# A change to a kernel

A Trainium2 kernel in raw Bass. Each change is traced through the code before it is run; then its result is given, and at the end why.

## The inputs

The reference program's inputs, by name, type and shape:

~~~text
x: float32 [3125, 128]
src: int32 [53125]
dst: int32 [53125]
edge_type_64: int32 [53125]
L0_gnn_W_self: float32 [128, 128]
L0_gnn_b_self: float32 [128]
L0_gnn_W_msg: float32 [128, 128]
L0_gnn_b_msg: float32 [128]
L0_gnn_rel_emb: float32 [64, 128]
L1_gnn_W1_l: float32 [128, 128]
L1_gnn_W1_r: float32 [128, 128]
L1_gnn_b1: float32 [128]
L1_gnn_W2_l: float32 [128, 128]
L1_gnn_W2_r: float32 [128, 128]
L1_gnn_b2: float32 [128]
~~~

## The kernel

This version passes the check below. Parts that the changes do not touch are left out, as marked.

~~~python
from contextlib import ExitStack
import math
import numpy as np
import concourse.bass as bass
from concourse import mybir
ALU = mybir.AluOpType
ACT = mybir.ActivationFunctionType
AX = mybir.AxisListType
F32 = mybir.dt.float32
F16 = mybir.dt.float16
I32 = mybir.dt.int32
P = 128
N = 3125
D = 128
E = 53125
RELATIONS = 64
REL_ROW = P - RELATIONS
GROUP = 4
PAIR = 2
PAIRS = GROUP // PAIR
TILES = 416
GROUPS = TILES // GROUP
FULL_TILES = E // P
REST = E - FULL_TILES * P
SLOTS = 2
RING = 2
BLOCKS = (N + P - 1) // P
TILE_W = 12
GROUP_W = 38
MOST_SHIFT = GROUP_W - TILE_W
HALVES = (slice(0, 13), slice(13, BLOCKS))
TILE_C = BLOCKS * TILE_W
TYPE_W = 19
TYPE_COL = (0, 5, 12, 19)
REL_C = (BLOCKS - 1 - HALVES[1].start) * GROUP_W
WIDTH = N + GROUP_W + 1
CHUNK = 512
CHUNKS = (N + CHUNK - 1) // CHUNK
LAST = N - CHUNK * (CHUNKS - 1)
SUB = CHUNK // P
ALL_CHUNKS = 3 * CHUNKS
SPLIT = 2048.0
SCALE = 256.0
LOADED = 2
NEXT = 4
LOW_AT, TYPE_AT, M_AT, WIN_AT = 0, P, 2 * P, 2 * P + TILE_C
HOT_C = WIN_AT + TYPE_W
LOW, TYPE, PLACED, OFFSET, FROM_BASE = range(5)
PART = 256
MARGIN = 22
EARLY_PARTS = 11
PACE = 8
READY = [math.ceil((PART * (h + 1) + MARGIN) * E / (N * P * GROUP)) for h in range(EARLY_PARTS)]
EARLY = EARLY_PARTS // 2
POSTED = EARLY - 1
DONE = [READY[2 * k + 1] + PACE for k in range(EARLY)]
X_PIECES = 5
X_PIECE = BLOCKS // X_PIECES
MOST_EDGES = 2048.0
MOST_VALUE = 60000.0
PEAKS = 10 + CHUNKS
EPS = 1e-5
NO_NODE = 4096
assert TYPE_COL[-1] + TYPE_W <= GROUP_W and GROUPS % (2 * NEXT) == 0
assert WIDTH % 2 == 0 and 13 * GROUP_W <= 512 and LAST <= P and CHUNKS == 7
assert N - (BLOCKS - 1) * P <= REL_ROW and X_PIECE * X_PIECES == BLOCKS
assert all(READY[h] + PACE < READY[h + 1] + 1 for h in range(EARLY_PARTS - 1))
assert READY[-1] + PACE < GROUPS and GROUPS % (4 * LOADED) == 0
def layer_of(q):
    return q // CHUNKS
def chunk_of(q):
    return q % CHUNKS
def nodes_of(q):
    return CHUNK if chunk_of(q) < CHUNKS - 1 else LAST
def tiles_of(q):
    return SUB if chunk_of(q) < CHUNKS - 1 else 1
def slot_of(q):
    return q % 2 if q >= EARLY else 0
def before(q):
    return q - 1 if q < EARLY else -1 if q == EARLY else q - 2
def summed_before(q):
    return q - 1 if q <= EARLY else -1 if q == EARLY + 1 else q - 2
def stored_in(slot):
    return 16 * ((CHUNKS + 1 - slot) // 2)
def normalised(q):
    return q if layer_of(q) == 0 else q - CHUNKS
def gnn_program(nc, x, src_t, dst_t, type_t, first_dst, rel_emb, w_msg, w_self, w1_l, w1_r,
                w2_l, w2_r, b_self, b_msg, b1, b2, x1_dram, h_dram, out):
    with ExitStack() as ctx:
        def sb(name, shape, dtype=F32):
            return ctx.enter_context(nc.sbuf_tensor(name, shape, dtype))
        def sem(name):
            return ctx.enter_context(nc.semaphore(name))
        A = sb("counts", [P, BLOCKS, WIDTH], F16)
        table0 = sb("table0", [P, BLOCKS, 2, D], F16)
        table1 = sb("table1", [P, BLOCKS, 2, D], F16)
        hot = sb("hot", [P, SLOTS, PAIRS, HOT_C, PAIR], F16)
        iota = sb("iota", [P, TILE_C, PAIR], F16)
        iota_type = sb("iota_type", [P, PAIRS, TYPE_W, PAIR], F16)
        edge = sb("edges", [P, 5, TILES], F16)
        next_node = sb("next_node", [P, GROUPS], F16)
        next_block = sb("next_block", [P, GROUPS], F16)
        next_hot = sb("next_hot", [P, 2, BLOCKS, NEXT], F16)
        base_i = sb("base", [P, GROUPS], I32)
        place_i = sb("place", [P, GROUPS, GROUP - 1], I32)
# ... lines 106 to 116 left out
        stats = sb("stats", [P, SUB, 6])
        moments = sb("moments", [P, SUB, 2])
        std = sb("std", [P, SUB])
        eps_col = sb("eps_col", [P, 1])
        peaks = sb("peaks", [P, PEAKS])
        limits = sb("limits", [P, PEAKS])
        over = sb("over", [P, PEAKS])
# ... lines 124 to 127 left out
            "p (b d) -> p b d", d=D)
        whole = A[:].rearrange("p b w -> p (b w)")
        lists = whole.bitcast(I32).rearrange("p (b w) -> p b w", b=BLOCKS)
        src_i, dst_i, type_i, block_i, first_i, start_i = (
            lists[:, block, WIDTH // 2 - TILES:WIDTH // 2] for block in range(6))
        later = hot[:].rearrange("p s h c t -> p (s h c t)").bitcast(F32)
        weights_later = later[:, 0:4 * D].rearrange("p (k d) -> p k d", d=D)
        sum_second = later[:, 4 * D:4 * D + CHUNK]
        new_second = later[:, 4 * D + CHUNK:4 * D + 2 * CHUNK]
        checks = later[:, 4 * D + 2 * CHUNK:4 * D + 2 * CHUNK + TILES]
        steps = later[:, 4 * D + 2 * CHUNK + TILES:4 * D + 2 * CHUNK + TILES + GROUPS]
        assert 4 * D + 2 * CHUNK + TILES + GROUPS <= SLOTS * HOT_C * GROUP // 2
        ident = new_first[:, 0:P]
        bias_in = scaled_flat[0:33].rearrange("p (k d) -> p k d", k=4)
        bias_rest = own_T[32:33, 0:3 * D].rearrange("p (k d) -> p k d", k=3)
        def by_tile(buffer):
            return buffer.rearrange("p (g t) -> p g t", t=GROUP)
        def sum_T(q):
            return (sum_first[:], sum_second)[slot_of(q)]
        def new(q):
            return (new_first[:], new_second)[slot_of(q)].rearrange("p (t d) -> p t d", d=D)
        scaled = scaled_flat[:].rearrange("p (t d) -> p t d", d=D)
        def rows(buffer, q):
            return buffer[0:LAST, 0, :] if tiles_of(q) == 1 else buffer
        def weight(layer, which):
# ... lines 153 to 156 left out
        def table_out(q):
            return (table1, table0)[layer_of(q)]
        def table_rows(table, q, part):
            first = chunk_of(q) * SUB
            if tiles_of(q) == 1:
                return table[0:LAST, first, part, :]
            return table[:, first:first + SUB, part, :]
        ps = ctx.enter_context(nc.psum_tensor("ps", [P, 8, 512], F32))
        DEG = 7
# ... lines 166 to 192 left out
        prep = sem("prep")
# ... lines 194 to 196 left out
        x_lo = sem("x_lo")
# ... lines 198 to 201 left out
        released = sem("released")
# ... lines 203 to 215 left out
        sigmoid_done = sem("sigmoid_done")
        ln_step = sem("ln_step")
        std_ready = sem("std_ready")
        rows_ready = sem("rows_ready")
        hi_ready = sem("hi_ready")
        lo_ready = sem("lo_ready")
        rows_stored = [sem(f"rows_stored{k}") for k in range(2)]
        check_step = sem("check_step")
# ... lines 224 to 226 left out
        flag_ready = sem("flag_ready")
        def wait_copied(eng, groups):
            for half in range(2):
                eng.wait_ge(copied[half], groups)
        free_words = whole.bitcast(F32)
        def placed(at, count, dtype=F32):
            piece = free_words[:, at:at + count]
            return (piece if dtype == F32 else piece.bitcast(dtype)), at + count
        g_iota, at = placed(0, N)
        g_hot, at = placed(at, N)
        g_mean_T, at = placed(at, N)
        g_rdeg, at = placed(at, N)
        g_rows_of_bias, at = placed(at, N)
        g_bias_rows = g_rows_of_bias[0:33]
        g_src, at = placed(at, TILES, I32)
        g_dst, at = placed(at, TILES, I32)
        g_type, at = placed(at, TILES, I32)
        g_dst_f, at = placed(at, TILES)
        g_index, at = placed(at, 2, I32)
        g_ones, at = placed(at, P)
        g_source, at = placed(at, D)
        g_relation, at = placed(at, D)
        g_own, at = placed(at, D)
        g_residual, at = placed(at, D)
        g_own_T, at = placed(at, P)
        g_mean_tile, at = placed(at, P)
        g_bias_tile, at = placed(at, P)
        g_sigmoid, at = placed(at, D)
        g_new, at = placed(at, D)
        g_stats, at = placed(at, 6)
        g_moments, at = placed(at, 2)
        g_std, at = placed(at, 1)
        g_flat, at = placed(at, 6 * D)
        g_weights = g_flat.rearrange("p (k d) -> p k d", k=6)
        g_flat, at = placed(at, 3 * D)
        g_bias_all = g_flat
        g_bias = g_flat[0:33].rearrange("p (k d) -> p k d", k=3)
        g_ident, at = placed(at, P)
        G_DENSE = slice(P, P + D)
        G_LOADS = 16 * (3 + 6 + 4)
# ... lines 267 to 420 left out
                    def dense(tile, size, layer=k - 1):
                        q = layer * BLOCKS + tile
                        hold(pe, gs_own, q * 32 + 32)
                        nc.tensor.transpose(ps[:, 7, 0:size], g_own[0:size],
                                            g_ident[0:size, 0:size]).then_inc(gs_turned, 1)
                        hold(pe, gs_own_T, q + 1)
                        to = ps[0:size, 7, G_DENSE]
                        keep = 33 if layer == 0 else 1
                        nc.tensor.matmul(to, g_mean_tile[:, 0:size],
                                         g_weights[:, 2 * layer, :], start=True, stop=False)
                        nc.tensor.matmul(to, g_own_T[:, 0:size], g_weights[:, 2 * layer + 1, :],
                                         start=False, stop=False)
                        nc.tensor.matmul(to, g_bias_tile[0:keep, 0:size],
                                         g_bias[0:keep, layer, :],
                                         start=False, stop=True).then_inc(gs_dense, 1)
# ... lines 436 to 495 left out
        block = ctx.enter_context(nc.Block())
# ... lines 497 to 531 left out
        def _(pool):
# ... lines 533 to 551 left out
            nc.gpsimd.memset(bias_sel[32:33, :], 1.0 / SPLIT).then_inc(constants, 1)
            nc.gpsimd.memset(rel_ones[REL_ROW:P, :], 1.0).then_inc(constants, 1)
            general_gpsimd(pool)
        @block.scalar
        def _(act):
            act.dma_start(first_i, first_dst.partition_broadcast(P)).then_inc(dst_in, 16)
            act.dma_start(type_i, type_t).then_inc(type_in, 16)
            def x_piece(piece):
                span = slice(piece * X_PIECE, (piece + 1) * X_PIECE)
                act.wait_ge(x_in[0], 16)
                if (piece + 1) * X_PIECE > BLOCKS // 2:
                    act.wait_ge(x_in[1], 48)
                nc.scalar.activation(table0[:, span, 0, :], stage_x[:, span], ACT.Copy,
                                     scale=SCALE).then_inc(x_hi, 1)
            def lead(q):
                nodes = nodes_of(q)
                act.wait_ge(agg_done, q + 1)
                if before(q) >= 0:
                    act.wait_ge(messages_done, before(q) + 1)
                if q == EARLY:
                    wait_copied(act, GROUPS)
                nc.scalar.activation(sum_T(q)[:, 0:nodes], ps[:, sums_bank(q), 0:nodes],
                                     ACT.Copy, scale=1.0 / SCALE).then_inc(sum_ready, 1)
            def turn_out(q):
                nodes = nodes_of(q)
                act.wait_ge(turned, q + 1)
                if q:
                    act.wait_ge(dense_done, q)
                else:
                    act.wait_ge(weights_ready, 3)
                nc.scalar.copy(own_T[:, 0:nodes], ps[:, turn_bank(q), 0:nodes]
                               ).then_inc(own_ready, 1)
            def scale(q):
                part = min(P, nodes_of(q))
                act.wait_ge(messages_done, q + 1)
                act.wait_ge(rdeg_ready, min(q, CHUNKS - 1) + 1)
                if q and layer_of(q - 1) == 1:
                    act.wait_ge(rows_ready, q)
                elif q:
                    act.wait_ge(y_ready, q)
                else:
                    act.wait_ge(weights_ready, 3)
                for t in range(tiles_of(q)):
                    tile = chunk_of(q) * SUB + t
                    last = nc.scalar.activation(
                        scaled[0:part, t], ps[0:part, messages_bank(q), t * D:(t + 1) * D],
                        ACT.Copy, scale=rdeg[0:part, tile:tile + 1])
                last.then_inc(messages_scaled, 1)
            def root(q):
                part = min(P, nodes_of(q))
                act.wait_ge(ln_step, 3 * normalised(q) + 2)
                if q:
                    act.wait_ge(rows_ready, q)
                nc.scalar.activation(std[0:part, 0:tiles_of(q)],
                                     moments[0:part, 0:tiles_of(q), 1],
                                     ACT.Sqrt, bias=eps_col[0:part]).then_inc(std_ready, 1)
            def gate(q):
                act.wait_ge(y_ready, q + 1)
                nc.scalar.activation(rows(scaled, q), rows(new(q), q), ACT.Sigmoid
                                     ).then_inc(sigmoid_done, 1)
            def high(q):
                act.wait_ge(rows_ready, q + 1)
                nc.scalar.activation(table_rows(table_out(q), q, 0), rows(new(q), q), ACT.Copy,
                                     scale=SCALE).then_inc(hi_ready, 1)
            act.wait_ge(base_ready, 1)
            for group in range(GROUPS):
# ... lines 618 to 628 left out
                if group < X_PIECES:
                    x_piece(group)
                for k in range(EARLY):
                    behind = group - DONE[k]
                    if behind == 1:
                        lead(k)
                    elif behind == 2:
                        turn_out(k)
                    elif behind == 8:
                        scale(k)
                    elif behind == 14:
                        root(k)
                    elif behind == 18:
                        high(k)
            for q in range(EARLY, ALL_CHUNKS):
                opens = chunk_of(q) == 0
# ... lines 645 to 662 left out
        @block.tensor
        def _(pe):
            def row(tile, at, width):
                return hot[:, tile // GROUP % SLOTS, tile % GROUP // PAIR, at:at + width,
                           tile % PAIR]
            def blocks_of(tile, half):
                return row(tile, M_AT, TILE_C).rearrange("p (b w) -> p b w", w=TILE_W)[
                    :, HALVES[half], :]
            def count(group, places):
                at = [slice(0, TILE_W)] + [bass.ds(value, TILE_W) for value in places]
                tiles = [GROUP * group + t for t in range(GROUP)]
                then, ends = group + 1, group == GROUPS - 1
                def blocks(half, t):
                    return nc.tensor.matmul(
                        window(group, half)[:, :, at[t]], row(tiles[t], LOW_AT, P),
# ... lines 678 to 710 left out
            def aggregate(q, blocks, first=0, width=None):
                table, nodes = table_in(q), nodes_of(q)
                width = width or nodes
                at = chunk_of(q) * CHUNK + first
                for b in blocks:
                    if q >= CHUNKS and chunk_of(q) == 0 and b % SUB == 0:
                        pe.wait_ge(lo_ready, (layer_of(q) - 1) * CHUNKS + b // SUB + 1)
                    if b == first == 0 and summed_before(q) >= 0:
                        pe.wait_ge(sum_ready, summed_before(q) + 1)
                    for part in range(2):
                        last = nc.tensor.matmul(
                            ps[:, sums_bank(q), first:first + width], table[:, b, part, :],
                            A[:, b, at:at + width], start=b == part == 0,
                            stop=b + 1 == BLOCKS and part == 1, skip_group_check=True)
                    if b + 1 == BLOCKS and first + width == nodes:
                        last.then_inc(agg_done, 1)
            def turn(q):
                if q:
                    pe.wait_ge(own_ready, q)
                else:
                    pe.wait_ge(weights_ready, 3)
                if q and turn_bank(q) == messages_bank(q - 1):
                    pe.wait_ge(messages_scaled, q)
                for t in range(tiles_of(q)):
                    size = min(P, nodes_of(q))
                    for part in range(2):
                        last = nc.tensor.matmul(
                            ps[:, turn_bank(q), t * P:t * P + size],
                            table_in(q)[:, chunk_of(q) * SUB + t, part, :], ident_h[:, 0:size],
                            start=part == 0, stop=part == 1, skip_group_check=True)
                last.then_inc(turned, 1)
            def count_degrees(q):
                if q:
                    pe.wait_ge(rdeg_ready, q)
                for t in range(tiles_of(q)):
                    size, tile = min(P, nodes_of(q)), q * SUB + t
                    last = nc.tensor.matmul(
                        ps[0:size, DEG, tile:tile + 1],
                        A[:, BLOCKS - 1, tile * P:tile * P + size], rel_ones[:, 0:1],
                        start=True, stop=True)
                last.then_inc(deg_done, 1)
            def dense(q, tiles):
# ... lines 753 to 780 left out
                if t + 1 == tiles_of(q):
                    last.then_inc(dense_done, 1)
            def all_tiles(q):
                return range(tiles_of(q))
            def parts(group):
                for h in range(EARLY_PARTS):
                    since = group - (READY[h] + 1)
                    if 0 <= since < PACE:
                        blocks = range(BLOCKS * since // PACE, BLOCKS * (since + 1) // PACE)
                        return h, blocks
                return None, ()
            pe.wait_ge(cleared, 1)
            pe.wait_ge(place_ready, 1)
            for group in range(GROUPS):
# ... lines 795 to 798 left out
                        skip_runtime_bounds_check_because="they have been clipped")[1]
                mine = group % LOADED * (GROUP - 1)
                count(group, places[mine:mine + GROUP - 1])
                part, blocks = parts(group)
                if part is not None:
                    if 0 in blocks:
                        wait_copied(pe, READY[part])
                        pe.wait_ge(x_lo, X_PIECES)
                    aggregate(part // 2, blocks, part % 2 * PART, PART)
                for k in range(EARLY):
                    behind = group - DONE[k]
                    if behind == 0:
                        turn(k)
                        count_degrees(k)
                    elif 3 <= behind < 3 + SUB:
                        dense(k, [behind - 3])
            wait_copied(pe, GROUPS)
            aggregate(EARLY, range(BLOCKS), PART, PART)
            turn(EARLY)
# ... lines 818 to 839 left out
        def _(dve):
            nc.vector.memset(stage_x[32:REL_ROW, BLOCKS - 1, :], 0.0).then_inc(pads_zero, 1)
            nc.vector.memset(next_node[:, GROUPS - 1:GROUPS], 0.0)
            nc.vector.memset(next_block[:, GROUPS - 1:GROUPS], 0.0)
            for slot in range(SLOTS):
                nc.vector.memset(hot[:, slot, :, TYPE_AT:TYPE_AT + P - RELATIONS, :], 0.0)
            for bank in range(2 * RING):
                last = nc.vector.memset(ps[:, bank, :], 0.0)
            last.then_inc(cleared, 1)
            early = GROUPS - 1
            def of_groups(count=GROUP):
                return base_i[:].unsqueeze(2).to_broadcast([P, GROUPS, count])
            dve.wait_ge(dst_in, 32)
            nc.vector.memset(first_i[:, 0:1], 0).then_inc(prep, 1)
            dve.wait_ge(prep, 1)
            nc.vector.tensor_scalar(base_i[:], by_tile(first_i)[:, :, 0], 0, N - 1, ALU.max,
                                    ALU.min).then_inc(base_ready, 1)
            dve.wait_ge(base_ready, 1)
            nc.vector.scalar_tensor_tensor(by_tile(start_i), of_groups(), float(MOST_SHIFT),
                                           by_tile(first_i), ALU.add, ALU.min).then_inc(prep, 1)
            nc.vector.tensor_tensor(by_tile(edge[:, FROM_BASE, :]), by_tile(dst_i), of_groups(),
                                    ALU.subtract).then_inc(prep, 1)
            dve.wait_ge(prep, 2)
            nc.vector.tensor_tensor(by_tile(start_i), by_tile(start_i), of_groups(), ALU.max
                                    ).then_inc(prep, 1)
            nc.vector.tensor_tensor(next_node[:, 0:early], by_tile(dst_i)[:, 0:early, GROUP - 1],
                                    base_i[:, 1:GROUPS], ALU.is_equal).then_inc(prep, 1)
            dve.wait_ge(prep, 4)
            nc.vector.tensor_tensor(edge[:, OFFSET, :], dst_i, start_i, ALU.subtract
                                    ).then_inc(prep, 1)
            nc.vector.tensor_tensor(place_i[:], by_tile(start_i)[:, :, 1:GROUP],
                                    of_groups(GROUP - 1), ALU.subtract
                                    ).then_inc(place_ready, 1)
            dve.wait_ge(src_in, 16)
            nc.vector.tensor_scalar(block_i, src_i, P.bit_length() - 1, None,
                                    ALU.arith_shift_right).then_inc(prep, 1)
            dve.wait_ge(prep, 7)
            nc.vector.scalar_tensor_tensor(edge[:, PLACED, :], block_i, float(TILE_W),
                                           edge[:, OFFSET, :], ALU.mult, ALU.add
                                           ).then_inc(prep, 1)
            nc.vector.scalar_tensor_tensor(edge[:, LOW, :], block_i, -float(P), src_i,
                                           ALU.mult, ALU.add).then_inc(prep, 1)
            nc.vector.scalar_tensor_tensor(next_block[:, 0:early],
                                           by_tile(block_i)[:, 0:early, GROUP - 1], float(P),
                                           next_node[:, 0:early], ALU.add, ALU.mult
                                           ).then_inc(prep, 1)
            dve.wait_ge(type_in, 16)
            nc.vector.tensor_scalar(edge[:, TYPE, :], type_i, 0, RELATIONS - 1, ALU.max, ALU.min
                                    ).then_inc(prep, 1)
            dve.wait_ge(prep, 11)
            dve.wait_ge(constants, 5)
            def one_hots(group):
                slot = group % SLOTS
                if group >= SLOTS:
                    dve.wait_ge(released, group - SLOTS + 1)
                if group % NEXT == 0:
                    nc.vector.tensor_tensor(
                        next_hot[:, group // NEXT % 2],
                        iota[:, P:P + BLOCKS, 0:1].to_broadcast([P, BLOCKS, NEXT]),
                        next_block[:, group:group + NEXT].unsqueeze(1).to_broadcast(
                            [P, BLOCKS, NEXT]), ALU.is_equal)
                for kind, at, width, numbers in (
                        (LOW, LOW_AT, P, None), (TYPE, TYPE_AT + REL_ROW, RELATIONS, None),
                        (PLACED, M_AT, TILE_C, None), (FROM_BASE, WIN_AT, TYPE_W, iota_type[:])):
                    if numbers is None:
                        numbers = iota[:, 0:width, :].unsqueeze(1).to_broadcast(
                            [P, PAIRS, width, PAIR])
                    last = nc.vector.tensor_tensor(
                        hot[:, slot, :, at:at + width, :], numbers,
                        edge[:, kind, group * GROUP:(group + 1) * GROUP].rearrange(
                            "p (h t) -> p h t", t=PAIR).unsqueeze(2).to_broadcast(
                            [P, PAIRS, width, PAIR]), ALU.is_equal)
                last.then_inc(v_hot, 1)
            def x_piece(piece):
                span = slice(piece * X_PIECE, (piece + 1) * X_PIECE)
                dve.wait_ge(x_hi, piece + 1)
                nc.vector.scalar_tensor_tensor(
                    table0[:, span, 1, :], stage_x[:, span], SCALE, table0[:, span, 0, :],
                    ALU.mult, ALU.subtract).then_inc(x_lo, 1)
            def constant(step):
                if step == 0:
# ... lines 921 to 959 left out
            CONSTANTS = 6
            def degrees(k):
                tiles = slice(k * SUB, k * SUB + tiles_of(k))
                part = min(P, nodes_of(k))
                dve.wait_ge(deg_done, k + 1)
                dve.wait_ge(deg_step, 2 * k + 1)
                nc.vector.tensor_copy(degree[0:part, tiles], ps[0:part, DEG, tiles]
                                      ).then_inc(deg_step, 1)
                dve.wait_ge(deg_step, 2 * k + 2)
                nc.vector.tensor_scalar(rdeg[:, tiles], degree[:, tiles], 1.0, None, ALU.max
                                        ).then_inc(deg_step, 1)
                dve.wait_ge(deg_step, 2 * k + 3)
                nc.vector.reciprocal(rdeg[:, tiles], rdeg[:, tiles]).then_inc(rdeg_ready, 1)
            def add_up(q):
# ... lines 974 to 981 left out
                nc.vector.tensor_tensor(rows(new(q), q), dense_rows(q), rows(scaled, q), ALU.add
                                        ).then_inc(y_ready, 1)
            def measure(q):
                size = min(P, nodes_of(q))
                dve.wait_ge(y_ready, q + 1)
                for t in range(tiles_of(q)):
                    last = nc.vector.bn_stats(stats[0:size, t], new(q)[0:size, t])
                last.then_inc(ln_step, 1)
            def combine(q):
                size = min(P, nodes_of(q))
                dve.wait_ge(ln_step, 3 * normalised(q) + 1)
                if q:
                    dve.wait_ge(rows_ready, q)
                for t in range(tiles_of(q)):
                    last = nc.vector.bn_aggr(moments[0:size, t], stats[0:size, t])
                last.then_inc(ln_step, 1)
            def invert(q):
                n, size = normalised(q), min(P, nodes_of(q))
                dve.wait_ge(std_ready, n + 1)
                nc.vector.reciprocal(std[0:size, 0:tiles_of(q)], std[0:size, 0:tiles_of(q)]
                                     ).then_inc(ln_step, 1)
            def normalise(q, tiles):
                n, size = normalised(q), min(P, nodes_of(q))
                dve.wait_ge(ln_step, 3 * n + 3)
                for t in tiles:
                    last = nc.vector.tensor_scalar(
                        new(q)[0:size, t], new(q)[0:size, t], moments[0:size, t, 0:1],
                        std[0:size, t:t + 1], ALU.subtract, ALU.mult)
                if t + 1 == tiles_of(q):
                    last.then_inc(rows_ready, 1)
            def swish(q):
                dve.wait_ge(sigmoid_done, chunk_of(q) + 1)
                nc.vector.tensor_tensor(rows(new(q), q), rows(new(q), q), rows(scaled, q),
                                        ALU.mult).then_inc(rows_ready, 1)
            def peak(q):
                dve.wait_ge(rows_ready, q + 1)
                size, at = min(P, nodes_of(q)), 10 + chunk_of(q)
                nc.vector.tensor_reduce(peaks[0:size, at:at + 1], new(q)[0:size, 0:tiles_of(q)],
                                        AX.XY, ALU.max, apply_absolute_value=True
                                        ).then_inc(check_step, 1)
            def low(q):
                dve.wait_ge(hi_ready, q + 1)
                dve.wait_ge(rows_ready, q + 1)
                nc.vector.scalar_tensor_tensor(
                    table_rows(table_out(q), q, 1), rows(new(q), q), SCALE,
                    table_rows(table_out(q), q, 0), ALU.mult, ALU.subtract
                ).then_inc(lo_ready, 1)
            def check_edges():
                within = by_tile(checks)
                from_base = by_tile(edge[:, FROM_BASE, :])
                floors = checks[:, 0:GROUPS]
                wait_copied(dve, GROUPS)
                nc.vector.memset(checks[:, FULL_TILES:TILES], 0.0).then_inc(check_step, 1)
                nc.vector.tensor_tensor(steps[:, 0:early], base_i[:, 1:GROUPS],
                                        base_i[:, 0:early], ALU.subtract).then_inc(check_step, 1)
                dve.wait_ge(check_step, 2)
                nc.vector.tensor_scalar(checks[:, 0:FULL_TILES], edge[:, OFFSET, 0:FULL_TILES],
                                        -(TILE_W - 1) / 2, None, ALU.add)
                nc.vector.tensor_scalar(checks[0:REST, FULL_TILES:TILES],
                                        edge[0:REST, OFFSET, FULL_TILES:TILES],
                                        -(TILE_W - 1) / 2, None, ALU.add).then_inc(check_step, 1)
                dve.wait_ge(check_step, 3)
                nc.vector.tensor_reduce(peaks[:, 0:1], checks, AX.X, ALU.max,
                                        apply_absolute_value=True).then_inc(check_step, 1)
# ... lines 1046 to 1051 left out
                nc.vector.tensor_scalar(within[0:REST, early:GROUPS, GROUP - 1],
                                        from_base[0:REST, early:GROUPS, GROUP - 1],
                                        middle, None, ALU.add).then_inc(check_step, 1)
                dve.wait_ge(check_step, 5)
                nc.vector.tensor_reduce(peaks[:, 9:10], checks, AX.X, ALU.max,
# ... lines 1057 to 1089 left out
                nc.vector.tensor_scalar(
                    peaks[:, 6:7], base_i[:, GROUPS - 1:GROUPS], -1.0, float(N - TILE_W),
                    ALU.mult, ALU.add).then_inc(check_step, 1)
                dve.wait_ge(check_step, 17)
                nc.vector.tensor_reduce(peaks[:, 5:6], floors, AX.X, ALU.max
# ... lines 1095 to 1100 left out
            CHECKS = 20
            for group in range(GROUPS):
                one_hots(group)
                if 3 <= group < 3 + X_PIECES:
                    x_piece(group - 3)
                if group == 3 + X_PIECES:
                    dve.wait_ge(x_lo, X_PIECES)
                    nc.vector.memset(table1[REL_ROW:P, BLOCKS - 1], 0.0)
                if 0 <= group - (4 + X_PIECES) < CONSTANTS:
                    constant(group - (4 + X_PIECES))
                for k in range(EARLY):
                    behind = group - DONE[k]
                    if behind == 4:
                        degrees(k)
                    elif behind == 11:
                        add_up(k)
                    elif behind == 12:
                        measure(k)
                    elif behind == 13:
                        combine(k)
                    elif behind == 17:
                        invert(k)
                    elif 18 <= behind < 18 + SUB // 2:
                        normalise(k, range(2 * (behind - 18), 2 * (behind - 17)))
                    elif behind == 22:
                        low(k)
            for q in range(EARLY - 1, ALL_CHUNKS):
                if EARLY <= q < CHUNKS:
                    degrees(q)
                if q == CHUNKS:
# ... lines 1131 to 1161 left out
def kernel(**inputs):
# ... lines 1163 to 1165 left out
    def lay(name, array):
        arrays[name] = np.ascontiguousarray(array)
# ... lines 1168 to 1187 left out
    args = {name: nc.dram_tensor(name, a.shape, mybir.dt.from_np(a.dtype),
                                 kind="ExternalInput").ap() for name, a in arrays.items()}
    for name, shape in (("x1_dram", (N, D)), ("h_dram", (N, D))):
        args[name] = nc.dram_tensor(name, shape, F32, kind="Internal").ap()
    args["out"] = nc.dram_tensor("out", (N, D), F32, kind="ExternalOutput").ap()
# ... lines 1193 to 1195 left out
~~~

## The check

Each version is built for the chip and then run in the instruction-level simulator with its race detector on. The run must end, and the outputs must be finite and agree with the reference within bounds. A version can fail by a data race, a semaphore race, a deadlock, NaN or inf, wrong values, a read of memory that it has not written, or a refusal by the build. The simulator fills memory that was never written with NaN and refuses most reads of bytes that still belong to an earlier tile. The race detector takes semaphore waits and drains, with what follows from them, as order. Queue order serves between TensorE's matmuls and transposes, except in the row-tile case below; on another engine it does not order a compute instruction's write after an earlier compute instruction's read, whatever the distance. It also counts as data races, when nothing orders them, two engines on one PSUM bank and 32-partition quadrant, reads included; two matmuls from different row tiles of one tiling mode into one bank and quadrant; and two Pool instructions in which different Q7 cores both read or both write the same 16 partitions, the cores being counted from each operand's start partition. A wait on an engine's compute instruction covers its earlier compute instructions. Most reads of SBUF or PSUM bytes last written under another tensor's name are refused, padding included.

## Change 1, to the kernel above

~~~diff
--- before.py
+++ after.py
@@ -22,7 +22,7 @@
 GROUPS = TILES // GROUP
 FULL_TILES = E // P
 REST = E - FULL_TILES * P
-SLOTS = 2
+SLOTS = 3
 RING = 2
 BLOCKS = (N + P - 1) // P
 TILE_W = 12
@@ -43,17 +43,44 @@
 SCALE = 256.0
 LOADED = 2
 NEXT = 4
-LOW_AT, TYPE_AT, M_AT, WIN_AT = 0, P, 2 * P, 2 * P + TILE_C
+TYPE_AT, LOW_AT, M_AT, WIN_AT = 0, P, 2 * P, 2 * P + TILE_C
 HOT_C = WIN_AT + TYPE_W
-LOW, TYPE, PLACED, OFFSET, FROM_BASE = range(5)
+PLACED, FROM_BASE = range(2)
+PIECE, PIECES = 64, 3
+assert RELATIONS == PIECE and REL_ROW + PIECES * PIECE == M_AT
+THIRD_SLOT = 12
 PART = 256
 MARGIN = 22
 EARLY_PARTS = 11
-PACE = 8
 READY = [math.ceil((PART * (h + 1) + MARGIN) * E / (N * P * GROUP)) for h in range(EARLY_PARTS)]
 EARLY = EARLY_PARTS // 2
 POSTED = EARLY - 1
-DONE = [READY[2 * k + 1] + PACE for k in range(EARLY)]
+def spread():
+    blocks, done, turns, tiles = [], [0] * EARLY, [0] * EARLY, [[0] * SUB for _ in range(EARLY)]
+    part, block, waiting = 0, 0, []
+    for group in range(GROUPS):
+        room = 4
+        if waiting and waiting[0][0] <= group:
+            k, t = waiting.pop(0)[1:]
+            room = 1
+            if t is None:
+                turns[k] = group
+                waiting = [(group + 2 + t, k, t) for t in range(SUB)]
+            else:
+                tiles[k][t] = group
+        first, count = block, 0
+        if part < EARLY_PARTS and group > READY[part]:
+            count = min(room, BLOCKS - block)
+        blocks.append((part, range(first, first + count)))
+        block += count
+        if block == BLOCKS:
+            if part % 2:
+                done[part // 2] = group
+                waiting.append((group + 1, part // 2, None))
+            part, block = part + 1, 0
+    return blocks, done, turns, tiles, (part, block)
+BEHIND, DONE, TURN, TILE, LEFT = spread()
+LAST_TILE = [groups[-1] for groups in TILE]
 X_PIECES = 5
 X_PIECE = BLOCKS // X_PIECES
 MOST_EDGES = 2048.0
@@ -64,8 +91,9 @@
 assert TYPE_COL[-1] + TYPE_W <= GROUP_W and GROUPS % (2 * NEXT) == 0
 assert WIDTH % 2 == 0 and 13 * GROUP_W <= 512 and LAST <= P and CHUNKS == 7
 assert N - (BLOCKS - 1) * P <= REL_ROW and X_PIECE * X_PIECES == BLOCKS
-assert all(READY[h] + PACE < READY[h + 1] + 1 for h in range(EARLY_PARTS - 1))
-assert READY[-1] + PACE < GROUPS and GROUPS % (4 * LOADED) == 0
+assert GROUPS % (4 * LOADED) == 0 and LEFT[0] == EARLY_PARTS - 1
+assert LAST_TILE[EARLY - 1] + 2 < GROUPS <= LAST_TILE[EARLY - 1] + 6
+assert LAST_TILE[POSTED - 1] + 19 < GROUPS
 def layer_of(q):
     return q // CHUNKS
 def chunk_of(q):
@@ -74,6 +102,10 @@
     return CHUNK if chunk_of(q) < CHUNKS - 1 else LAST
 def tiles_of(q):
     return SUB if chunk_of(q) < CHUNKS - 1 else 1
+def hot_slot(group):
+    return group % 2 if group < THIRD_SLOT else (group - THIRD_SLOT + 2) % SLOTS
+def hot_before(group):
+    return max((g for g in range(group) if hot_slot(g) == hot_slot(group)), default=-1)
 def slot_of(q):
     return q % 2 if q >= EARLY else 0
 def before(q):
@@ -94,10 +126,11 @@
         A = sb("counts", [P, BLOCKS, WIDTH], F16)
         table0 = sb("table0", [P, BLOCKS, 2, D], F16)
         table1 = sb("table1", [P, BLOCKS, 2, D], F16)
-        hot = sb("hot", [P, SLOTS, PAIRS, HOT_C, PAIR], F16)
+        hot = sb("hot", [P, SLOTS - 1, PAIRS, HOT_C, PAIR], F16)
         iota = sb("iota", [P, TILE_C, PAIR], F16)
         iota_type = sb("iota_type", [P, PAIRS, TYPE_W, PAIR], F16)
-        edge = sb("edges", [P, 5, TILES], F16)
+        edge = sb("edges", [P, 2, TILES], F16)
+        edge_row = sb("edge_rows", [P, TILES // PAIR, PIECES, PAIR], F16)
         next_node = sb("next_node", [P, GROUPS], F16)
         next_block = sb("next_block", [P, GROUPS], F16)
         next_hot = sb("next_hot", [P, 2, BLOCKS, NEXT], F16)
@@ -117,6 +150,7 @@
         stats = sb("stats", [P, SUB, 6])
         moments = sb("moments", [P, SUB, 2])
         std = sb("std", [P, SUB])
+        offset = sb("offset", [P, SUB])
         eps_col = sb("eps_col", [P, 1])
         peaks = sb("peaks", [P, PEAKS])
         limits = sb("limits", [P, PEAKS])
@@ -128,15 +162,19 @@
             "p (b d) -> p b d", d=D)
         whole = A[:].rearrange("p b w -> p (b w)")
         lists = whole.bitcast(I32).rearrange("p (b w) -> p b w", b=BLOCKS)
-        src_i, dst_i, type_i, block_i, first_i, start_i = (
-            lists[:, block, WIDTH // 2 - TILES:WIDTH // 2] for block in range(6))
+        src_i, dst_i, type_i, block_i, first_i, start_i, offset_i = (
+            lists[:, block, WIDTH // 2 - TILES:WIDTH // 2] for block in range(7))
+        third_at = EARLY * SUB - SUB
+        third_hot = table1[:, third_at:BLOCKS].rearrange("p b s d -> p (b s d)")[
+            :, 0:PAIRS * HOT_C * PAIR].rearrange("p (h c t) -> p h c t", h=PAIRS, t=PAIR)
+        hot_slots = (hot[:, 0], hot[:, 1], third_hot)
         later = hot[:].rearrange("p s h c t -> p (s h c t)").bitcast(F32)
         weights_later = later[:, 0:4 * D].rearrange("p (k d) -> p k d", d=D)
         sum_second = later[:, 4 * D:4 * D + CHUNK]
         new_second = later[:, 4 * D + CHUNK:4 * D + 2 * CHUNK]
         checks = later[:, 4 * D + 2 * CHUNK:4 * D + 2 * CHUNK + TILES]
         steps = later[:, 4 * D + 2 * CHUNK + TILES:4 * D + 2 * CHUNK + TILES + GROUPS]
-        assert 4 * D + 2 * CHUNK + TILES + GROUPS <= SLOTS * HOT_C * GROUP // 2
+        assert 4 * D + 2 * CHUNK + TILES + GROUPS <= (SLOTS - 1) * HOT_C * GROUP // 2
         ident = new_first[:, 0:P]
         bias_in = scaled_flat[0:33].rearrange("p (k d) -> p k d", k=4)
         bias_rest = own_T[32:33, 0:3 * D].rearrange("p (k d) -> p k d", k=3)
@@ -216,6 +254,7 @@
         sigmoid_done = sem("sigmoid_done")
         ln_step = sem("ln_step")
         std_ready = sem("std_ready")
+        offset_ready = sem("offset_ready")
         rows_ready = sem("rows_ready")
         hi_ready = sem("hi_ready")
         lo_ready = sem("lo_ready")
@@ -556,6 +595,7 @@
         def _(act):
             act.dma_start(first_i, first_dst.partition_broadcast(P)).then_inc(dst_in, 16)
             act.dma_start(type_i, type_t).then_inc(type_in, 16)
+            nc.scalar.activation(offset[0:1, 0:1], nc.const_aps.tensor(0.0, [1, 1], F32), ACT.Sqrt)
             def x_piece(piece):
                 span = slice(piece * X_PIECE, (piece + 1) * X_PIECE)
                 act.wait_ge(x_in[0], 16)
@@ -609,6 +649,13 @@
                 act.wait_ge(y_ready, q + 1)
                 nc.scalar.activation(rows(scaled, q), rows(new(q), q), ACT.Sigmoid
                                      ).then_inc(sigmoid_done, 1)
+            def normalise(q, tiles):
+                act.wait_ge(offset_ready, q + 1)
+                for t in tiles:
+                    last = nc.scalar.activation(new(q)[:, t], new(q)[:, t], ACT.Identity,
+                                                bias=offset[:, t:t + 1], scale=std[:, t:t + 1])
+                if t + 1 == SUB:
+                    last.then_inc(rows_ready, 1)
             def high(q):
                 act.wait_ge(rows_ready, q + 1)
                 nc.scalar.activation(table_rows(table_out(q), q, 0), rows(new(q), q), ACT.Copy,
@@ -629,16 +676,18 @@
                 if group < X_PIECES:
                     x_piece(group)
                 for k in range(EARLY):
-                    behind = group - DONE[k]
-                    if behind == 1:
+                    if group == DONE[k]:
                         lead(k)
-                    elif behind == 2:
+                    if group == TURN[k]:
                         turn_out(k)
+                    behind = group - LAST_TILE[k]
+                    if behind == 2:
+                        scale(k)
                     elif behind == 8:
-                        scale(k)
-                    elif behind == 14:
                         root(k)
-                    elif behind == 18:
+                    elif 13 <= behind < 13 + SUB // 2:
+                        normalise(k, range(2 * (behind - 13), 2 * (behind - 12)))
+                    elif behind == 15:
                         high(k)
             for q in range(EARLY, ALL_CHUNKS):
                 opens = chunk_of(q) == 0
@@ -663,8 +712,8 @@
         @block.tensor
         def _(pe):
             def row(tile, at, width):
-                return hot[:, tile // GROUP % SLOTS, tile % GROUP // PAIR, at:at + width,
-                           tile % PAIR]
+                return hot_slots[hot_slot(tile // GROUP)][
+                    :, tile % GROUP // PAIR, at:at + width, tile % PAIR]
             def blocks_of(tile, half):
                 return row(tile, M_AT, TILE_C).rearrange("p (b w) -> p b w", w=TILE_W)[
                     :, HALVES[half], :]
@@ -782,13 +831,6 @@
                     last.then_inc(dense_done, 1)
             def all_tiles(q):
                 return range(tiles_of(q))
-            def parts(group):
-                for h in range(EARLY_PARTS):
-                    since = group - (READY[h] + 1)
-                    if 0 <= since < PACE:
-                        blocks = range(BLOCKS * since // PACE, BLOCKS * (since + 1) // PACE)
-                        return h, blocks
-                return None, ()
             pe.wait_ge(cleared, 1)
             pe.wait_ge(place_ready, 1)
             for group in range(GROUPS):
@@ -799,19 +841,19 @@
                         skip_runtime_bounds_check_because="they have been clipped")[1]
                 mine = group % LOADED * (GROUP - 1)
                 count(group, places[mine:mine + GROUP - 1])
-                part, blocks = parts(group)
-                if part is not None:
+                for k in range(EARLY):
+                    if group == TURN[k]:
+                        turn(k)
+                        count_degrees(k)
+                    elif group in TILE[k]:
+                        dense(k, [TILE[k].index(group)])
+                part, blocks = BEHIND[group]
+                if len(blocks):
                     if 0 in blocks:
                         wait_copied(pe, READY[part])
                         pe.wait_ge(x_lo, X_PIECES)
                     aggregate(part // 2, blocks, part % 2 * PART, PART)
-                for k in range(EARLY):
-                    behind = group - DONE[k]
-                    if behind == 0:
-                        turn(k)
-                        count_degrees(k)
-                    elif 3 <= behind < 3 + SUB:
-                        dense(k, [behind - 3])
+            aggregate(EARLY, range(LEFT[1], BLOCKS), 0, PART)
             wait_copied(pe, GROUPS)
             aggregate(EARLY, range(BLOCKS), PART, PART)
             turn(EARLY)
@@ -841,12 +883,16 @@
             nc.vector.memset(stage_x[32:REL_ROW, BLOCKS - 1, :], 0.0).then_inc(pads_zero, 1)
             nc.vector.memset(next_node[:, GROUPS - 1:GROUPS], 0.0)
             nc.vector.memset(next_block[:, GROUPS - 1:GROUPS], 0.0)
-            for slot in range(SLOTS):
-                nc.vector.memset(hot[:, slot, :, TYPE_AT:TYPE_AT + P - RELATIONS, :], 0.0)
+            for slot in range(SLOTS - 1):
+                nc.vector.memset(hot_slots[slot][:, :, TYPE_AT:TYPE_AT + REL_ROW, :], 0.0)
             for bank in range(2 * RING):
                 last = nc.vector.memset(ps[:, bank, :], 0.0)
             last.then_inc(cleared, 1)
             early = GROUPS - 1
+            def by_pair(piece):
+                return edge_row[:, :, piece, :]
+            def in_pairs(listed):
+                return listed.rearrange("p (h t) -> p h t", t=PAIR)
             def of_groups(count=GROUP):
                 return base_i[:].unsqueeze(2).to_broadcast([P, GROUPS, count])
             dve.wait_ge(dst_in, 32)
@@ -865,47 +911,59 @@
             nc.vector.tensor_tensor(next_node[:, 0:early], by_tile(dst_i)[:, 0:early, GROUP - 1],
                                     base_i[:, 1:GROUPS], ALU.is_equal).then_inc(prep, 1)
             dve.wait_ge(prep, 4)
-            nc.vector.tensor_tensor(edge[:, OFFSET, :], dst_i, start_i, ALU.subtract
-                                    ).then_inc(prep, 1)
             nc.vector.tensor_tensor(place_i[:], by_tile(start_i)[:, :, 1:GROUP],
                                     of_groups(GROUP - 1), ALU.subtract
                                     ).then_inc(place_ready, 1)
+            nc.vector.tensor_tensor(offset_i, dst_i, start_i, ALU.subtract).then_inc(prep, 1)
             dve.wait_ge(src_in, 16)
             nc.vector.tensor_scalar(block_i, src_i, P.bit_length() - 1, None,
                                     ALU.arith_shift_right).then_inc(prep, 1)
             dve.wait_ge(prep, 7)
+            nc.vector.scalar_tensor_tensor(by_pair(1), in_pairs(block_i), -float(P), in_pairs(src_i),
+                                           ALU.mult, ALU.add).then_inc(prep, 1)
             nc.vector.scalar_tensor_tensor(edge[:, PLACED, :], block_i, float(TILE_W),
-                                           edge[:, OFFSET, :], ALU.mult, ALU.add
-                                           ).then_inc(prep, 1)
-            nc.vector.scalar_tensor_tensor(edge[:, LOW, :], block_i, -float(P), src_i,
-                                           ALU.mult, ALU.add).then_inc(prep, 1)
+                                           offset_i, ALU.mult, ALU.add).then_inc(prep, 1)
             nc.vector.scalar_tensor_tensor(next_block[:, 0:early],
                                            by_tile(block_i)[:, 0:early, GROUP - 1], float(P),
                                            next_node[:, 0:early], ALU.add, ALU.mult
                                            ).then_inc(prep, 1)
+            dve.wait_ge(prep, 8)
+            nc.vector.tensor_scalar(by_pair(2), by_pair(1), -float(PIECE), None, ALU.add
+                                    ).then_inc(prep, 1)
             dve.wait_ge(type_in, 16)
-            nc.vector.tensor_scalar(edge[:, TYPE, :], type_i, 0, RELATIONS - 1, ALU.max, ALU.min
+            nc.vector.tensor_scalar(by_pair(0), in_pairs(type_i), 0, RELATIONS - 1, ALU.max, ALU.min
                                     ).then_inc(prep, 1)
-            dve.wait_ge(prep, 11)
+            dve.wait_ge(prep, 12)
             dve.wait_ge(constants, 5)
             def one_hots(group):
-                slot = group % SLOTS
-                if group >= SLOTS:
-                    dve.wait_ge(released, group - SLOTS + 1)
+                rows = hot_slots[hot_slot(group)]
+                pairs = slice(group * PAIRS, (group + 1) * PAIRS)
+                if group == THIRD_SLOT:
+                    dve.wait_ge(x_lo, X_PIECES)
+                    nc.vector.memset(rows[:, :, TYPE_AT:TYPE_AT + REL_ROW, :], 0.0)
+                if hot_before(group) >= 0:
+                    dve.wait_ge(released, hot_before(group) + 1)
                 if group % NEXT == 0:
+                    if group >= 2 * NEXT:
+                        dve.wait_ge(released, group - NEXT)
                     nc.vector.tensor_tensor(
                         next_hot[:, group // NEXT % 2],
                         iota[:, P:P + BLOCKS, 0:1].to_broadcast([P, BLOCKS, NEXT]),
                         next_block[:, group:group + NEXT].unsqueeze(1).to_broadcast(
                             [P, BLOCKS, NEXT]), ALU.is_equal)
+                nc.vector.tensor_tensor(
+                    rows[:, :, TYPE_AT + REL_ROW:M_AT, :].rearrange(
+                        "p h (k c) t -> p h k c t", c=PIECE),
+                    iota[:, 0:PIECE, :].unsqueeze(1).unsqueeze(1).to_broadcast(
+                        [P, PAIRS, PIECES, PIECE, PAIR]),
+                    edge_row[:, pairs].unsqueeze(3).to_broadcast(
+                        [P, PAIRS, PIECES, PIECE, PAIR]), ALU.is_equal)
                 for kind, at, width, numbers in (
-                        (LOW, LOW_AT, P, None), (TYPE, TYPE_AT + REL_ROW, RELATIONS, None),
-                        (PLACED, M_AT, TILE_C, None), (FROM_BASE, WIN_AT, TYPE_W, iota_type[:])):
-                    if numbers is None:
-                        numbers = iota[:, 0:width, :].unsqueeze(1).to_broadcast(
-                            [P, PAIRS, width, PAIR])
+                        (PLACED, M_AT, TILE_C, iota[:].unsqueeze(1).to_broadcast(
+                            [P, PAIRS, TILE_C, PAIR])),
+                        (FROM_BASE, WIN_AT, TYPE_W, iota_type[:])):
                     last = nc.vector.tensor_tensor(
-                        hot[:, slot, :, at:at + width, :], numbers,
+                        rows[:, :, at:at + width, :], numbers,
                         edge[:, kind, group * GROUP:(group + 1) * GROUP].rearrange(
                             "p (h t) -> p h t", t=PAIR).unsqueeze(2).to_broadcast(
                             [P, PAIRS, width, PAIR]), ALU.is_equal)
@@ -1000,6 +1058,10 @@
                 dve.wait_ge(std_ready, n + 1)
                 nc.vector.reciprocal(std[0:size, 0:tiles_of(q)], std[0:size, 0:tiles_of(q)]
                                      ).then_inc(ln_step, 1)
+            def displace(q):
+                dve.wait_ge(ln_step, 3 * normalised(q) + 3)
+                nc.vector.scalar_tensor_tensor(offset[:], moments[:, :, 0], -1.0, std[:],
+                                               ALU.mult, ALU.mult).then_inc(offset_ready, 1)
             def normalise(q, tiles):
                 n, size = normalised(q), min(P, nodes_of(q))
                 dve.wait_ge(ln_step, 3 * n + 3)
@@ -1035,11 +1097,22 @@
                 nc.vector.tensor_tensor(steps[:, 0:early], base_i[:, 1:GROUPS],
                                         base_i[:, 0:early], ALU.subtract).then_inc(check_step, 1)
                 dve.wait_ge(check_step, 2)
-                nc.vector.tensor_scalar(checks[:, 0:FULL_TILES], edge[:, OFFSET, 0:FULL_TILES],
+                nc.vector.tensor_scalar(within[:, :, 0], from_base[:, :, 0],
                                         -(TILE_W - 1) / 2, None, ALU.add)
-                nc.vector.tensor_scalar(checks[0:REST, FULL_TILES:TILES],
-                                        edge[0:REST, OFFSET, FULL_TILES:TILES],
-                                        -(TILE_W - 1) / 2, None, ALU.add).then_inc(check_step, 1)
+                nc.vector.scalar_tensor_tensor(within[:, 0:early, 1:GROUP],
+                                               from_base[:, 0:early, 1:GROUP],
+                                               -(TILE_W - 1) / 2, place_i[:, 0:early],
+                                               ALU.add, ALU.subtract)
+                nc.vector.scalar_tensor_tensor(within[:, early:GROUPS, 1:GROUP - 1],
+                                               from_base[:, early:GROUPS, 1:GROUP - 1],
+                                               -(TILE_W - 1) / 2,
+                                               place_i[:, early:GROUPS, 0:GROUP - 2],
+                                               ALU.add, ALU.subtract)
+                nc.vector.scalar_tensor_tensor(within[0:REST, early:GROUPS, GROUP - 1],
+                                               from_base[0:REST, early:GROUPS, GROUP - 1],
+                                               -(TILE_W - 1) / 2,
+                                               place_i[0:REST, early:GROUPS, GROUP - 2],
+                                               ALU.add, ALU.subtract).then_inc(check_step, 1)
                 dve.wait_ge(check_step, 3)
                 nc.vector.tensor_reduce(peaks[:, 0:1], checks, AX.X, ALU.max,
                                         apply_absolute_value=True).then_inc(check_step, 1)
@@ -1103,27 +1176,27 @@
                 one_hots(group)
                 if 3 <= group < 3 + X_PIECES:
                     x_piece(group - 3)
-                if group == 3 + X_PIECES:
-                    dve.wait_ge(x_lo, X_PIECES)
-                    nc.vector.memset(table1[REL_ROW:P, BLOCKS - 1], 0.0)
                 if 0 <= group - (4 + X_PIECES) < CONSTANTS:
                     constant(group - (4 + X_PIECES))
                 for k in range(EARLY):
-                    behind = group - DONE[k]
-                    if behind == 4:
+                    if group == TURN[k] + 5:
                         degrees(k)
-                    elif behind == 11:
+                    behind = group - LAST_TILE[k]
+                    if behind == 6:
                         add_up(k)
+                    elif behind == 7:
+                        measure(k)
+                    elif behind == 8:
+                        combine(k)
                     elif behind == 12:
-                        measure(k)
+                        invert(k)
                     elif behind == 13:
-                        combine(k)
-                    elif behind == 17:
-                        invert(k)
-                    elif 18 <= behind < 18 + SUB // 2:
-                        normalise(k, range(2 * (behind - 18), 2 * (behind - 17)))
-                    elif behind == 22:
+                        displace(k)
+                    elif behind == 19:
                         low(k)
+            wait_copied(dve, GROUPS)
+            nc.vector.memset(table1[32:REL_ROW, BLOCKS - 1], 0.0)
+            nc.vector.memset(table1[REL_ROW:P, BLOCKS - 1], 0.0)
             for q in range(EARLY - 1, ALL_CHUNKS):
                 if EARLY <= q < CHUNKS:
                     degrees(q)
~~~

### Trace

1. The hunks in diff order.
- Constants: `SLOTS = 3`; TYPE before LOW in `hot`; `edge` cut to two lists; `PIECES` and `THIRD_SLOT` added.
- `spread()` replaces PACE and gives DONE, TURN, TILE, BEHIND, LEFT.
- `hot_slot` and `hot_before` added.
- Buffers: `hot` keeps two slots, `edge_row` and `offset` are new, `offset_i` lies in A block 6, `third_hot` lies in `table1`.
- ACT: a first Sqrt, `normalise`, new group timings.
- PE: `row`, turn and dense ahead of aggregate, a remainder aggregate.
- DVE: memsets, prep chain, `one_hots`, `displace`, `check_edges`, timings, and the `table1` memsets behind the group loop.

2. Schedule by hand. READY = 10,18,27,35,44,52,61,69,78,86,95.
- Part 0 runs in groups 11..17 and part 1 in 19..25, so DONE[0]=25, TURN 26, tiles 28..31.
- Part 2 takes one block in each of 28..31, then finishes at 37. Part 3 takes 38..44: DONE 44, TURN 45, tiles 47..50.
- Next come DONE 61, tiles 64..67; DONE 78, tiles 81..84; DONE 95, TURN 96, tiles 98..101.
- Part 10 takes 1, 4, then 1×4, 4, 4 blocks in 96..103, so LEFT=(10,17).
- The asserts: 101+2<104<=107 and 84+19=103<104. They hold. `aggregate(EARLY, range(17, 25), 0, PART)` completes the 25 blocks, so no block is lost.

3. Does the third slot fit, and who uses those bytes? `third_at`=16, and 9 blocks × 256 = 2304 elements against 2×575×2 = 2300. High and low for k≤3 write blocks 0..15. Chunk 4 has LAST_TILE 101, so its high at 116 is outside the group loop. The stage_x line is partly left out. If it aliases `table1`, as the old x_lo wait suggests, group 12 starts with `dve.wait_ge(x_lo, X_PIECES)`, behind every x_hi and x_lo read. That closes it for the printed accesses.

4. Slot reuse: 12→slot 2 (no predecessor), 13→0 (predecessor 10, released 11), 14→1 (released 12), 15→2 (released 13), 103→(91+2)%3=0 (predecessor 100). PE picks the same slot through `hot_slot(tile // GROUP)`. `third_hot` has columns 0..63 zeroed at group 12 and the rest written by the three compares, so all 575 columns are defined.

5. Is `next_hot` overwritten too soon, now that the slot wait is looser? Group 12 writes half 1, which held groups 4..7, and waits released 8. Group 100 waits released 96, while its half held 92..95. The reader in count is left out; if it reads its own group's entry before releasing, the explicit wait suffices.

6. Hot layout. REL_ROW=64 and 64+3·64=256=M_AT. Piece 0 is the type at rows 64..127, piece 1 compares low with 0..63, piece 2 compares low-64 with 0..63. LOW_AT=128 receives exactly the one-hot of low. Negative piece 2 values match nothing.

7. Operand legality of the five-dim compare. Output strides in the free dims are 1150,128,2,1, folding to two dims. `iota` has zero steps of 2 and 3, then folds to a run of 128. `edge_row` has h stride 6 and k stride 2, folding to 6, then 64 at step 0, then 2: three dims. Three-dim patterns are what the Trainium skill's page on DVE scalar operands and raw-bit mode gives the tensor_tensor layout. The folding is in the builder and unseen, so a small risk remains.

8. Prep counts: memset 1, start 2, FROM_BASE 3, max 4, next_node 5, offset_i 6, block_i 7. `dve.wait_ge(prep, 7)` precedes by_pair(1) 8, PLACED 9, next_block 10. Wait 8 covers by_pair(1) before by_pair(2) reads it (11), type is 12, and wait 12 ends it. `offset_i` takes A columns 2332..3163 of block 6. Window copies come there late, behind v_hot, so they follow the DVE reads.

9. ACT `normalise`. It reads `std`, `offset` and `new`, and waits `offset_ready` q+1. Displace waits ln_step 3q+3, set by invert; measure's reads of `new` are earlier on DVE. For q=0, displace falls in group 44, normalise in 44 and 45, high in 46, low in 50. Does the next round overwrite too early? Combine(1) at 58 waits rows_ready 1 before writing `moments`, so displace(1) also follows ACT's reads of `offset`. Root(1) has the same wait on `std`. For rows_ready, ACT gives increments 1..4, and DVE gives the fifth behind combine(4), which waits 4, so no wait has two possible setters. The algebra x·std − mean·std matches.

10. Initial Sqrt. It writes offset[0:1,0:1]. Displace(0) follows invert(0), which waits `std_ready` from a later ACT instruction. Ordered.

11. Can the timings deadlock? Group 25: ACT copies its windows before lead(0), and PE's aggregate at 25 needs only count(25). Turn_out at 26 needs PE's turn at 26. Scale(0) at 33 needs degrees at DVE 31 and dense at PE 31. Add_up at 37 needs scale at 33. Root at 39 needs combine at 39, and invert at 43 needs root. Low at 50 needs high at 46. For k=4: degrees 101, scale 103, add_up after the loop. Every wait points to the same or an earlier group. Inside dense and add_up the lines are left out.

12. PSUM. Aggregate(1) block 0 at group 28 waits sum_ready 1, given by lead(0) at 25. Dense between aggregates touches other banks as far as printed. Aggregate(5) block 0 at 96 waits sum_ready 5 from lead at 95.

13. Final `table1` padding. Block 24 needs zeros in partitions 53..127, since aggregation reads all 128. After `wait_copied(dve, GROUPS)` partitions 32..63 and 64..127 are zeroed in both halves. High(6) writes 0..52 behind rows_ready, set by DVE after the memsets. Low(6) waits hi_ready. Blocks 16..23 are rewritten wholly by chunks 4 and 5, behind the same wait, so PE's one-hot reads are finished.

14. `check_edges`. Offset becomes from_base − place − 5.5, with tile 0 having start equal to base. The last tile (415) is written only on 5 partitions over the earlier zero memset, after check_step 2. Increments remain 3 at that wait, so the later numbers hold.

15. Space: `edge` loses 2496 bytes per partition and `edge_row` takes 208·6·2=2496, with 16 bytes for `offset`. Growth is negligible.

16. Weighing. No printed line shows a fault. The riskiest new access is the third one-hot slot inside `table1`, closed by the x_lo wait at group 12 and by `wait_copied(dve, GROUPS)` before the memsets. What remains is operand folding in the wide compare, and add_up and count, which are left out. The forecast is a pass.

Verdict before the run: it passes the check (chance of passing: 82 in 100).

### Result

The version passed the check. It also gave the right result on a Trainium2 chip.

## Why change 1 passed

A near version failed with a data race:

~~~text
RaceCondition: Single-core race (core 0)
READ(edge_rows) without proper synchronization with prior op WRITE(edge_rows) which is DVE instruction #19, but this READ is only synchronized with DVE instructions through #18.
Prior Instruction I-11121 : DVE TensorScalarPtr wait:S[prep]>=7 out=[dt.float16@edge_rows_set+2:[[1248, 128], [6, 208], [1, 2]]] in=[dt.int32@counts_set+5912:[[39550, 128], [1, 416]], -128, dt.int32@counts_set+1166:[[39550, 128], [1, 416]]] op0=AluOpType.mult reverse0=False op1=AluOpType.add reverse1=False apply_transpose=False is_tensor_scalar_addr=False is_scalar_tensor_tensor=True is_tensor_tensor_scan=False negate_second_output=False  update:S[prep]++1
[cut]
~~~

From that version to this one:

~~~diff
--- before.py
+++ after.py
@@ -928,4 +928,5 @@
                                            next_node[:, 0:early], ALU.add, ALU.mult
                                            ).then_inc(prep, 1)
+            dve.wait_ge(prep, 8)
             nc.vector.tensor_scalar(by_pair(2), by_pair(1), -float(PIECE), None, ALU.add
                                     ).then_inc(prep, 1)
~~~

One place where the change can break is the new chain inside `edge_row`. `by_pair(1)` is written as low = src − 128·block, and `by_pair(2)` is then computed from it on the same engine. In this version `dve.wait_ge(prep, 8)` stands between them. The `prep` count is 7 after `block_i`, and the `by_pair(1)` write makes it 8, so the read is ordered.

The near version lacks only that wait. Its message names the write: `out=dt.float16@edge_rows_set+2`, partition step 1248, then `[6, 208]` and `[1, 2]`, which is piece 1, issued under `wait:S[prep]>=7`. It is DVE instruction #19, and the read is synchronized only through #18. The reader is not printed, but it follows from the code: the `by_pair(2)` `tensor_scalar` is the one read of `edge_row` ahead of `dve.wait_ge(prep, 12)`, and the added wait stands directly before it.

The rule comes from the message and from the Trainium skill's VectorE page: queue order and the DRAIN do not make a same-engine read after a write safe, and a semaphore does. That page also says that one intervening DVE op removed the stale read in its measurements. The `PLACED` and `next_block` writes intervene here, so harm of the near version on a chip is not run and unclear.

The result also bears out the other new accesses, such as the third slot in `table1`, on the simulator and on the chip.

The trace in hindsight. The forecast was right. Step 8 decided it: it counts `by_pair(1)` as 8 and notes "Wait 8 covers by_pair(1) before by_pair(2) reads it", the exact hazard of the near version. Step 16 ranked the slot in `table1` as riskiest and did not name this chain.

The recounted numbers hold: READY, the spread ending in (10,17), 2304 against 2300 elements, and 2496 bytes both for the three lists taken from `edge` together and for `edge_row`.

The result settles the doubt in step 7 about folding the wide compare, which built and ran. It also covers what rested on left-out lines: the stage_x placement in step 3, the `next_hot` reader in step 5, the window copies in step 8, the later normalisation in step 9, and dense and add_up in step 11.

To carry over. When a change derives one DVE list from another just written on the same engine, count the semaphore up to the producer's own increment and check that a wait with at least that value stands before the reader, even with other DVE instructions between them.
